# A change to a kernel

A Trainium2 kernel in raw Bass. Each change is traced through the code before it is run; then its result is given, and at the end why.

## The inputs

The reference program's inputs, by name, type and shape:

~~~text
x: float32 [32, 56, 56, 128]
L0_conv_norm1_g: float32 [128]
L0_conv_norm1_b: float32 [128]
L0_conv_qkv_w: float32 [384, 128]
L0_conv_qkv_b: float32 [384]
L0_conv_rel_pos_table: float32 [169, 16]
L0_conv_proj_w: float32 [128, 128]
L0_conv_proj_b: float32 [128]
L0_conv_norm2_g: float32 [128]
L0_conv_norm2_b: float32 [128]
L0_conv_fc1_w: float32 [512, 128]
L0_conv_fc1_b: float32 [512]
L0_conv_fc2_w: float32 [128, 512]
L0_conv_fc2_b: float32 [128]
~~~

## The kernel

This version passes the check below. Parts that the changes do not touch are left out, as marked.

~~~python
from contextlib import ExitStack
import numpy as np
import concourse.bass as bass
from concourse import mybir
F32 = mybir.dt.float32
F16 = mybir.dt.float16
ALU = mybir.AluOpType
ACT = mybir.ActivationFunctionType
AX_X = mybir.AxisListType.X
B, H, W, C = 32, 56, 56, 128
WS, SS = 7, 3
NH = 16
HD = C // NH
HID = 4 * C
CH = HID // C
NW = W // WS
WT = WS * WS
BT = NW * WT
NU = NW // 2
TP = 2 * W
# ... lines 21 to 24 left out
HB = NH // 2
NG, NR = 4, 4
GQ, EQ = 4, 4
HP = 64
MAX_ROW = 3
MASK_ROWS = 2 * WT
BIAS_ROWS = MASK_ROWS + 8
KP = HP + WT
# ... lines 33 to 38 stand in the diff
                      mxq_fixed, own_rows, parts, classes_k, classes_q, spread, out):
    xr = x.rearrange("b h w c -> (b h) w c")
    outr = out.rearrange("b h w c -> (b h) w c")
# ... lines 42 to 46 left out
    with ctx:
        w_p = sb("w_p", [C, C])
        wq_hi, wq_lo, wk_hi, wk_lo, wv_hi, wv_lo = (
            sb(n, [C, C], F16) for n in ("wq_hi", "wq_lo", "wk_hi", "wk_lo", "wv_hi", "wv_lo"))
        w1_hi, w1_lo = (sb(n, [C, HID], F16) for n in ("w1_hi", "w1_lo"))
        w_2 = sb("w_2", [C, CH, C])
        col = sb("col", [C, 7 + CH])
        G1, B1, G2, B2, BQ, BK, BV, BF = range(8)
        proj_b = sb("proj_b", [TP, C])
        fc2_b = sb("fc2_b", [TP, C])
        idn = sb("idn", [C, C])
# ... lines 58 to 60 left out
        bias = sb("bias", [C, 2, HB * WT], F16)
# ... lines 62 to 70 left out
        z1, z2 = x_in, sb("z2", [TP, WS, C])
        yT_hi, yT_lo = ([sb(f"{n}{e}", [C, NW, 2, HP], F16) for e in range(2)] for n in ("yT_hi", "yT_lo"))
        q_hi, q_lo, k_hi, k_lo = (sb(n, [C, NW, 2, WT], F16) for n in ("q_hi", "q_lo", "k_hi", "k_lo"))
# ... lines 74 to 78 left out
        neg_maxT = sb("neg_maxT", [C, 2, WT], F16)
        v_own = sb("v_own", [C, NW, NH, VC])
        probs = sb("probs", [C, 4, NH * WT])
        pv_sb = sb("pv_sb", [C, NG, BT])
        oT_raw = sb("oT_raw", [C, 2, BT])
        sums = sb("sums", [C, 2, WT])
        r_hi, r_lo = (sb(n, [C, 2, WT], F16) for n in ("r_hi", "r_lo"))
# ... lines 86 to 92 stand in the diff
        h_hi, h_lo = (sb(n, [C, WS * TP], F16) for n in ("h_hi", "h_lo"))
        hid = sb("hid", [C, CH, WS * TP])
        y_out = sb("y_out", [TP, WS, C])
        bias_k, bias_q = (hid[:, j, :].rearrange("p (h q) -> p h q", h=NH) for j in range(2))
        part_hi, part_lo = (hid[:, 2, :].bitcast(F16).rearrange("p (a c) -> p a c", a=2)[:, a] for a in range(2))
        w_1, bv_wide = hid[:, 3, 0:HID], hid[:, 3, HID:HID + TP]
        w_q, w_k, w_v, w_vp = (oT_raw[:, k // 3, (k % 3) * C:(k % 3 + 1) * C] for k in range(4))
        strips_k, strips_q = (nc.dram_tensor(n, [WS, NH, (2 * WS - 1) * WS], F32, kind="Internal").ap()
                              for n in ("strips_k", "strips_q"))
# ... lines 102 to 109 stand in the diff
         s_h_lo, s_fc1, s_gelu, s_fc2, s_fin, s_stored, s_bd1, s_bd2, s_zero, s_init, s_initp, s_inita, s_bt,
# ... lines 111 to 117 stand in the diff
                "o_in", "sums_in", "r_sums_ready", "r_high_ready", "r_rest_ready", "r_low_ready",
                "r_rows_in", "r_spread", "oT_ready", "projected", "x_res_loaded", "x_res_biased",
                "x1_ready", "stats2_done", "moments2_done", "var_eps2_done", "rstd2_done",
# ... lines 121 to 124 left out
        N_MX, N_ST, N_NEG, N_O, N_SUM, N_RR = (16 * k for k in (5, 15, 4, 2, 2, 2))
        def v_place(im, b):
            rows_ = slice(HP * im, HP * im + WT)
# ... lines 128 to 134 stand in the diff
            return n > k
        def loads(n, edge):
            return 64 * (n + 1) - 32 * EDGE if edge else 32 * (n + 1)
        def band_dmas(eng, dram, tile, n, edge, store, signal):
            for im in range(2):
                if edge:
                    base = (n - EDGE) * (2 * H) + im * H
                    pieces = ((base + H - WS + SS, 0, WS - SS), (base, WS - SS, SS))
                else:
                    base = (n % PAIRS_OF_IMAGES) * (2 * H) + (n // PAIRS_OF_IMAGES) * WS + SS + im * H
                    pieces = ((base, 0, WS),)
                for row, i0, k in pieces:
                    d = dram[bass.ds(row, k), :, :].rearrange("r w c -> w r c")
                    s = tile[W * im:W * im + W, i0:i0 + k, :]
                    eng.dma_start(d if store else s, s if store else d).then_inc(signal, 16)
# ... lines 150 to 155 left out
        def _(sp):
# ... lines 157 to 162 left out
            for dst, src in ((w_q, wqT), (w_k, wkT), (w_v, wvT), (w_vp, wvpT), (w_p, wpT), (w_1, w1T), (col, cols)):
                sp.dma_start(dst[:, :], src).then_inc(s_w, 16)
            sp.dma_start(w_2[:, :, :], w2T.rearrange("(a p) n -> p a n", p=C)).then_inc(s_w, 16)
            sp.dma_start(proj_b[:, :], rows[0:1, :].to_broadcast([TP, C])).then_inc(s_w, 16)
            sp.dma_start(fc2_b[:, :], rows[1:2, :].to_broadcast([TP, C])).then_inc(s_w, 16)
# ... lines 168 to 179 left out
            def body(t, edge, odd):
                n = t - 1
                if exists(n):
                    if past(n, 0):
                        sp.wait_ge(s_r_lo, n)
                    sp.wait_ge(s_pv_sb, NU * (n + 1))
                    for im in range(2):
                        sp.dma_start(sums[:, im, :], pv_sb[2 + im:C:32, :, :]).then_inc(s_sum_dma, 16)
                    if past(n, 0):
                        sp.wait_ge(s_oT, n)
                    for im in range(2):
                        sp.dma_start(oT_raw[:, im, :], pv_sb[im:C:4, :, :]).then_inc(s_o_dma, 16)
                n = t + 2
                if exists(n) and n != 0:
                    sp.wait_ge(s_t1, n)
                    band_dmas(sp, xr, x_in, n, edge(n), False, s_x)
                n = t
                if exists(n):
                    sp.wait_ge(s_negT, n + 1)
                    for e in range(EQ):
# ... lines 200 to 205 stand in the diff
                        sp.wait_ge(s_spread, n)
                    sp.wait_ge(s_r_lo, n + 1)
                    for k, r_part in enumerate((r_hi, r_lo)):
                        sp.dma_start(r_rows[NH * k:NH * (k + 1), :, :],
                                     r_part[:, :, :].rearrange("p m q -> p (m q)")).then_inc(s_rr_dma, 16)
                n = t + 1
                if exists(n):
                    if past(n, 0):
                        sp.wait_ge(s_rows, NW * n)
# ... lines 215 to 221 stand in the diff
                        sp.dma_start(mx_k[32 * e:32 * (e + 1):4, :, e, :],
                                     k_hi[32 * e:32 * (e + 1), :, :, :].rearrange("c w m q -> c (w m q)")
                                     ).then_inc(s_mx_dma, 16)
                    if past(n, 1):
# ... lines 226 to 232 stand in the diff
                        for e in range(EQ):
# ... lines 234 to 243 stand in the diff
                        sp.wait_ge(s_x1, 2 * n)
                    band_dmas(sp, xr, x_res, n, edge(n), False, s_xres_dma)
            turns(body)
            sp.wait_ge(s_stored, loads(STEPS - 1, True))
        @block.gpsimd
        def _(pool):
            for dst, src in ((idn, ident), (own, own_rows), (is_part, parts), (sel, spread)):
                pool.dma_start(dst[:, :], src).then_inc(s_const, 16)
            pool.dma_start(eye_k[:, :, :, :], eye).then_inc(s_const, 16)
            for e in range(2):
                pool.dma_start(mx_q[e][:, :, :], mxq_fixed[e]).then_inc(s_const, 16)
            nc.gpsimd.memset(half[:, :], -0.5)
            for e in range(2):
# ... lines 257 to 259 left out
                last = nc.gpsimd.memset(st_k[e][:, :, :], 1.0)
            last.then_inc(s_initp, 1)
            def norm(n, s_mom, mv, ve, s_ve, rs, s_rs, mr, s_mr, nm, s_nm, src, z, s_free, s_z):
                pool.wait_ge(s_mom, n + 1)
                nc.gpsimd.tensor_scalar(ve[:, :], mv[:, :, 1], 1.0, EPS, ALU.mult, ALU.add).then_inc(s_ve, 1)
# ... lines 265 to 269 left out
                nc.gpsimd.tensor_scalar(nm[:, :], mr[:, :], -1.0, 0.0, ALU.mult, ALU.add).then_inc(s_nm, 1)
# ... lines 271 to 273 left out
                for i in range(WS):
                    last = nc.gpsimd.tensor_scalar(z[:, i, :], src[:, i, :], rs[:, i:i + 1], nm[:, i:i + 1],
                                                   ALU.mult, ALU.add)
                last.then_inc(s_z, 1)
            def body(t, edge, odd):
                n = t - 1
                if exists(n):
# ... lines 281 to 289 left out
                    nc.gpsimd.tensor_scalar(r_lo[:, :, :], sums[:, :, :], LOW_SCALE, 0.0,
                                            ALU.mult, ALU.add).then_inc(s_r_lo, 1)
                    if n == 0:
                        pool.wait_ge(s_w, 16 * N_W)
                        pool.wait_ge(s_init, 2)
                    pool.wait_ge(s_xres_dma, loads(n, edge(n)))
                    nc.gpsimd.tensor_tensor(x_res[:, :, :], x_res[:, :, :],
                                            proj_b[:, :].unsqueeze(1).to_broadcast([TP, WS, C]),
                                            ALU.add).then_inc(s_xres, 1)
                n = t - 2
                if exists(n):
                    if past(n, 0):
                        pool.wait_ge(s_fin, 2 * n)
                    nc.gpsimd.tensor_tensor(x1_b[:, :, :], x1[:, :, :],
                                            fc2_b[:, :].unsqueeze(1).to_broadcast([TP, WS, C]),
                                            ALU.add).then_inc(s_x1b, 1)
# ... lines 306 to 313 left out
        def _(act):
            act.wait_ge(s_w, 16 * N_W)
            nc.scalar.mul(w_q, w_q, HD ** -0.5).then_inc(s_inita, 1)
            nc.scalar.mul(col[:, BQ:BQ + 1], col[:, BQ:BQ + 1], HD ** -0.5).then_inc(s_inita, 1)
            act.wait_ge(s_inita, 2)
            def load_table(function):
                nc.scalar.activation(scrap[:, :], col[0:1, 0:1], function)
            def exp_pair(n, w):
                if w >= 4 or past(n, 0):
                    act.wait_ge(s_pv, NU * n + w // 2 - 1)
                act.wait_ge(s_st, NW * n + w + 1)
                b = 2 + 2 * (w % 2)
                nc.scalar.activation(probs[0:KP, w % 4, :].rearrange("p (b c) -> p b c", b=2),
                                     ps[0:KP, b:b + 2, 0:HB * WT], ACT.Exp).then_inc(s_exp, 1)
            def copy_pv(n, u):
                act.wait_ge(s_pv, NU * n + u + 1)
                if u == 0 and past(n, 0):
# ... lines 331 to 387 stand in the diff
                if exists(n):
                    if past(n, 0):
                        act.wait_ge(s_pv, NU * n)
                    else:
                        act.wait_ge(s_init, 2)
                    for b in range(2):
                        act.wait_ge(s_v, 2 * n + b + 1)
                        nc.scalar.activation(v_place(1, b), v_made(1, b), ACT.Copy).then_inc(s_vown_b, 1)
# ... lines 396 to 402 stand in the diff
        def _(dve):
            steps = [0]
            def then(ins):
                steps[0] += 1
                ins.then_inc(s_bt, 1)
                dve.wait_ge(s_bt, steps[0])
            def stats(src, st, rows_):
                for i in range(*rows_):
                    last = nc.vector.bn_stats(st[:, i, :], src[:, i, :])
                return last
            def aggregate(n, st, s_st_, mv, s_mv):
                dve.wait_ge(s_st_, n + 1)
                for i in range(WS):
                    last = nc.vector.bn_aggr(mv[:, i, :], st[:, i, :])
                last.then_inc(s_mv, 1)
            def norm1(n, edge):
                dve.wait_ge(s_x, loads(n, edge(n)))
                if past(n, 0):
                    dve.wait_ge(s_z1, n)
                stats(x_in, st1, (0, WS)).then_inc(s_st1, 1)
                aggregate(n, st1, s_st1, mv1, s_ln1)
            nc.vector.memset(hid[:, 0:2, :], 0.0).then_inc(s_zero, 1)
# ... lines 425 to 427 left out
            then(nc.vector.memset(v_own[:, :, :, :], 0.0))
            dve.wait_ge(s_const, 16 * N_CONST)
            dve.wait_ge(s_w, 16 * N_W)
            for im in range(2):
                nc.vector.tensor_copy(v_own[0:KP, :, :, 2 + im].rearrange("p w h -> p (w h)"),
# ... lines 433 to 450 stand in the diff
            then(nc.vector.tensor_tensor(part_lo, flat_k, part_hi, ALU.subtract))
            then(nc.vector.tensor_scalar(part_lo, part_lo, is_part[:, 1:2], None, ALU.mult))
            then(nc.vector.scalar_tensor_tensor(part_hi, part_hi, is_part[:, 0:1], part_lo, ALU.mult, ALU.add))
            nc.vector.tensor_copy(bias[:, :, :].rearrange("p b c -> p (b c)"), part_hi)
            then(nc.vector.tensor_copy(mx_k[:, :, :, :].rearrange("p g e (u k) -> p (g e) u k", k=WT),
# ... lines 456 to 469 stand in the diff
                    dve.wait_ge(s_maxT, n)
                nc.vector.tensor_reduce(
                    neg_max[0:KP, :, :, w].rearrange("p e g -> p g e"),
                    ps[0:KP, 0:2, :].rearrange("p b (g c) -> p (b g) c", g=2)[:, :, 0:EQ * WT].rearrange(
# ... lines 474 to 525 stand in the diff
                    dve.wait_ge(s_spread, n + 1)
                    if past(n, 0):
                        dve.wait_ge(s_proj, 2 * n)
                    dst = oT[:, :, :].rearrange("p i (m c) -> p i m c", m=2)
                    a = oT_raw[:, :, :].rearrange("p m (w i j) -> p m w i j", w=NW, i=WS)
                    r = tokens_of(0)[:, :, 0:2 * WT].rearrange("p w (m i j) -> p m w i j", m=2, i=WS)
                    last_w, kept = NW - 1, WS - SS
# ... lines 533 to 540 left out
                    div(dst[:, :, :, 0:SS], a[:, :, last_w, :, kept:WS].rearrange("p m i j -> p i m j"),
                        r[:, :, last_w, :, kept:WS].rearrange("p m i j -> p i m j")).then_inc(s_oT, 1)
                n = t
                if exists(n):
                    if past(n, 0):
                        dve.wait_ge(s_pv, NU * n)
                    dve.wait_ge(s_v, 2 * n + 1)
                    nc.vector.tensor_copy(v_place(0, 0), v_made(0, 0)).then_inc(s_vown, 1)
                n = t - 1
                if exists(n):
# ... lines 551 to 553 left out
                    for p, (i0, i1) in enumerate(HALVES):
                        dve.wait_ge(s_proj, 2 * n + p + 1)
                        nc.vector.tensor_tensor(x1[:, i0:i1, :], tokens_of(0)[0:TP, i0:i1, :], x_res[:, i0:i1, :],
                                                ALU.add).then_inc(s_x1, 1)
                    dve.wait_ge(s_x1, 2 * (n + 1))
                n = t
                if exists(n):
                    dve.wait_ge(s_v, 2 * n + 2)
                    nc.vector.tensor_copy(v_place(0, 1), v_made(0, 1)).then_inc(s_vown, 1)
                for w in range(NW):
# ... lines 564 to 566 left out
                    if exists(n):
                        if w in (0, 1):
                            stats(x1, st2, (2 * w, 2 * w + 2))
                        if w == 2:
# ... lines 571 to 576 stand in the diff
            mm = nc.tensor.matmul
# ... lines 578 to 591 stand in the diff
                first = (g % 2) * step
                return ps[HP * im:HP * im + WT, bank + g // 2, first:first + EQ * WT].rearrange("p (e q) -> p e q", e=EQ)
            def max_logits(n, w, edge):
                if w == 0:
                    pe.wait_ge(s_mx_dma, N_MX * (n + 1))
# ... lines 597 to 603 stand in the diff
                    for im in range(2):
                        span = slice((2 * w + im) * WT, (2 * w + im + 1) * WT)
                        last = mm(group(im, 0, g, 256), mx_q[edge(n)][:, g, span], mx_k[:, g, :, span],
                                  start=True, stop=True)
                last.then_inc(s_rows, 1)
            def max_transposed(n):
                pe.wait_ge(s_max, NW * (n + 1))
                if past(n, 0):
# ... lines 612 to 636 stand in the diff
                    for g in (2 * b, 2 * b + 1):
                        for im in range(2):
# ... lines 639 to 693 stand in the diff
                    if past(n, 0):
                        pe.wait_ge(s_max, NW * n)
                    for i in range(WS):
                        last = nc.tensor.transpose(tokens_of(0)[:, i, 0:TP], z1[:, i, :], idn[0:TP, 0:TP])
# ... lines 698 to 735 stand in the diff
                        last = mm(tokens_of(0)[:, 4 * b:4 * b + 4, 0:2 * WT], sel[:, :], r_rows[:, 4 * b:4 * b + 4, :],
# ... lines 737 to 755 stand in the diff
                n = t - 1
                if exists(n):
                    pe.wait_ge(s_oT, n + 1)
                    for i0, i1 in HALVES:
# ... lines 760 to 777 stand in the diff
    from concourse.bass_utils import run_bass_kernel_spmd
    p = {k.removeprefix("L0_conv_"): np.asarray(v) for k, v in inputs.items()}
    by_row = np.arange(C).reshape(GQ, EQ, HD).transpose(1, 2, 0).reshape(-1)
    by_quadrant = np.arange(C).reshape(NG, NR, HD).transpose(1, 2, 0).reshape(-1)
# ... lines 782 to 832 left out
~~~

## The check

Each version is built for the chip and then run in the instruction-level simulator with its race detector on. The run must end, and the outputs must be finite and agree with the reference within bounds. A version can fail by a data race, a semaphore race, a deadlock, NaN or inf, wrong values, a read of memory that it has not written, or a refusal by the build. The simulator fills memory that was never written with NaN and refuses most reads of bytes that still belong to an earlier tile.

## Change 1, to the kernel above

~~~diff
--- before.py
+++ after.py
@@ -33,6 +33,8 @@
 VC = 32
 EPS = 1e-5
 HALVES = ((0, 4), (4, 7))
+FC2_PARTS = ((0, 3), (3, 7))
+HT = WS * TP // 2
 W_SCALE = 64.0
 LOW_SCALE = 2048.0
 def swin_block_kernel(nc, x, wqT, wkT, wvT, wvpT, wpT, w1T, w2T, cols, rows, table_k, table_q, ident, eye,
@@ -86,7 +88,6 @@
         r_rows = sb("r_rows", [2 * NH, NW, 2 * WT], F16)
         sel = sb("sel", [2 * NH, C], F16)
         oT = sb("oT", [C, WS, TP])
-        yT = oT[:, :, :].rearrange("p i c -> p (i c)").rearrange("p (m w q) -> p m w q", m=2, w=NW)
         x_res = sb("x_res", [TP, WS, C])
         x1 = sb("x1", [TP, WS, C])
         x1_b = sb("x1_b", [TP, WS, C])
@@ -102,8 +103,9 @@
         ps = ctx.enter_context(nc.psum_tensor("ps", [C, 8, 512], F32))
         def tokens_of(bank):
             return ps[:, bank:bank + 2, :].rearrange("p b (i c) -> p (b i) c", c=C)
-        maxT_ps = ps[:, 7, 3 * C:4 * C]
-        (s_w, s_const, s_x, s_st1, s_ln1, s_ve1, s_rs1, s_mr1, s_nm1, s_z1, s_t1, s_yT, s_qk, s_hi, s_lo,
+        maxT_ps = ps[:, 6, NG * 2 * WT:NG * 2 * WT + KP]
+        bp_ps, sums_ps = ps[0:TP, 6, 0:C], ps[:, 7, 2 * C:4 * C]
+        (s_w, s_const, s_x, s_st1, s_ln1, s_ve1, s_rs1, s_mr1, s_nm1, s_z1, s_t1, s_qk, s_hi, s_lo,
          s_v, s_vown, s_mx_dma, s_rows, s_max, s_maxT, s_negT, s_st_dma, s_neg_dma, s_st, s_exp, s_pv,
          s_pv_sb, s_o_dma, s_sum_dma, s_rsum, s_r_hi, s_r_rest, s_r_lo, s_rr_dma, s_spread, s_oT, s_proj,
          s_xres_dma, s_xres, s_x1, s_st2, s_ln2, s_ve2, s_rs2, s_mr2, s_nm2, s_z2, s_x1b, s_t2, s_h_hi,
@@ -111,7 +113,7 @@
          s_bv, s_bp_mm, s_vown_b, s_y_hi, s_y_lo, s_w_split) = (
             sem(n) for n in (
                 "weights_in", "constants_in", "x_loaded", "stats1_done", "moments1_done", "var_eps1_done",
-                "rstd1_done", "mean_rstd1_done", "neg_mean1_done", "z1_ready", "z1_transposed", "yT_ready",
+                "rstd1_done", "mean_rstd1_done", "neg_mean1_done", "z1_ready", "z1_transposed",
                 "qk_projected", "qk_high_ready", "qk_low_ready", "v_projected", "v_own_ready",
                 "max_operands_in", "max_logits_ready", "max_taken", "max_transposed", "neg_maxT_ready",
                 "core_operands_in", "neg_max_in", "logits_ready", "exp_done", "pv_done", "pv_copied",
@@ -128,7 +130,7 @@
             return v_own[rows_, 4 * b:4 * b + 4, :, :].rearrange("p w h (d s) -> p w h d s", s=4)[:, :, :, :, im]
         def v_made(im, b):
             rows_ = slice(HP * im, HP * im + WT)
-            return ps[rows_, 6 + b, :].rearrange("p (w h d) -> p w h d", w=4, h=NH)
+            return ps[rows_, 7 - b, :].rearrange("p (w h d) -> p w h d", w=4, h=NH)
         def exists(n):
             return 0 <= n < STEPS
         def past(n, k):
@@ -200,6 +202,10 @@
                         row = 32 * e + MAX_ROW
                         sp.dma_start(st_q[odd(0)][row:row + 1, e, :, :].rearrange("p g c -> p (g c)"),
                                      neg_maxT[32 * e:32 * (e + 1), :, :]).then_inc(s_neg_dma, 16)
+                n = t - 3
+                if exists(n):
+                    sp.wait_ge(s_fin, 2 * (n + 1))
+                    band_dmas(sp, outr, y_out, n, edge(n), True, s_stored)
                 n = t - 1
                 if exists(n):
                     if past(n, 0):
@@ -215,7 +221,7 @@
                     else:
                         sp.wait_ge(s_init, 2)
                         sp.wait_ge(s_initp, 1)
-                    sp.wait_ge(s_hi, 4 * (n + 1))
+                    sp.wait_ge(s_hi, 2 * (n + 1))
                     sp.dma_start(mx_q[edge(n)][0:C:4, :, :],
                                  q_hi[:, :, :, :].rearrange("c w m q -> c (w m q)")).then_inc(s_mx_dma, 16)
                     for e in range(EQ):
@@ -226,7 +232,7 @@
                         sp.wait_ge(s_st, NW * (n - 1))
                     if past(n, 0):
                         sp.wait_ge(s_st_dma, N_ST * n)
-                    sp.wait_ge(s_lo, 4 * (n + 1))
+                    sp.wait_ge(s_lo, 2 * (n + 1))
                     for term, (qq, kk) in enumerate(((q_hi, k_hi), (q_hi, k_lo), (q_lo, k_hi))):
                         sp.dma_start(st_k[odd(1)][term:C:4, :, :],
                                      kk[:, :, :, :].rearrange("c w m q -> c (w m q)")).then_inc(s_st_dma, 16)
@@ -234,10 +240,6 @@
                             sp.dma_start(st_q[odd(1)][32 * e + term:32 * (e + 1):4, e, :, :],
                                          qq[32 * e:32 * (e + 1), :, :, :].rearrange("c w m q -> c (w m q)")
                                          ).then_inc(s_st_dma, 16)
-                n = t - 3
-                if exists(n):
-                    sp.wait_ge(s_fin, 2 * (n + 1))
-                    band_dmas(sp, outr, y_out, n, edge(n), True, s_stored)
                 n = t
                 if exists(n):
                     if past(n, 0):
@@ -331,57 +333,62 @@
                     act.wait_ge(s_o_dma, N_O * n)
                     act.wait_ge(s_sum_dma, N_SUM * n)
                 nc.scalar.activation(pv_sb[:, :, 2 * u * WT:2 * (u + 1) * WT],
-                                     ps[:, 6 + u % 2, 0:NG * 2 * WT].rearrange("p (g q) -> p g q", g=NG),
+                                     ps[:, 6, 0:NG * 2 * WT].rearrange("p (g q) -> p g q", g=NG),
                                      ACT.Copy).then_inc(s_pv_sb, 1)
-            def gelu(n, m):
-                c, (i0, i1) = m % CH, HALVES[m // CH]
-                if m % CH == 0 and past(n, 0):
-                    act.wait_ge(s_fc2, 2 * n - 1 + m // CH)
-                act.wait_ge(s_fc1, 2 * CH * n + m + 1)
-                nc.scalar.activation(hid[:, c, i0 * TP:i1 * TP], ps[:, 2 + m % 4, 0:(i1 - i0) * TP],
+            def gelu(n, c):
+                if c == 0 and past(n, 0):
+                    act.wait_ge(s_fc2, 2 * n)
+                act.wait_ge(s_fc1, CH * n + c + 1)
+                bank = 2 + 2 * (c % 2)
+                nc.scalar.activation(hid[:, c, :].rearrange("p (b q) -> p b q", b=2), ps[:, bank:bank + 2, 0:HT],
                                      ACT.Gelu, bias=col[:, BF + c:BF + c + 1], scale=1 / W_SCALE).then_inc(s_gelu, 1)
             def body(t, edge, odd):
+                n = t - 2
+                if exists(n):
+                    act.wait_ge(s_t2, n + 1)
+                    if past(n, 0):
+                        act.wait_ge(s_fc1, CH * n)
+                    nc.scalar.activation(h_hi[:, :].rearrange("p (i c) -> p i c", c=TP),
+                                         tokens_of(2)[:, 0:WS, 0:TP], ACT.Copy).then_inc(s_h_hi, 1)
                 if exists(t - 1):
                     copy_pv(t - 1, NU - 1)
                 n = t + 1
                 if exists(n):
                     act.wait_ge(s_t1, n + 1)
-                    if past(n, 0):
-                        act.wait_ge(s_y_lo, n)
+                    if past(n, 1):
+                        act.wait_ge(s_v, 2 * (n - 1))
+                    else:
+                        act.wait_ge(s_initp, 1)
                     src = tokens_of(0)[:, 0:WS, 0:TP].rearrange("p i (m c) -> p i m c", m=2)
-                    dst = yT[:, :, :, :].rearrange("p m w (i j) -> p m w i j", i=WS)
+                    dst = yT_hi[odd(1)][:, :, :, 0:WT].rearrange("p w m (i j) -> p w m i j", i=WS)
                     last_w = NW - 1
                     kept = WS - SS
                     def put(o, a):
                         return nc.scalar.activation(o, a, ACT.Copy)
                     for im in range(2):
-                        put(dst[:, im, 0:last_w, :, :].rearrange("p w i j -> p i w j"),
+                        put(dst[:, 0:last_w, im, :, :].rearrange("p w i j -> p i w j"),
                             src[:, :, im, SS:SS + last_w * WS].rearrange("p i (w j) -> p i w j", j=WS))
-                    put(dst[:, :, last_w, :, 0:kept].rearrange("p m i j -> p i m j"),
+                    put(dst[:, last_w, :, :, 0:kept].rearrange("p m i j -> p i m j"),
                         src[:, :, :, W - kept:W])
-                    put(dst[:, :, last_w, :, kept:WS].rearrange("p m i j -> p i m j"),
-                        src[:, :, :, 0:SS]).then_inc(s_yT, 1)
-                n = t - 2
-                if exists(n):
-                    act.wait_ge(s_t2, n + 1)
-                    if past(n, 0):
-                        act.wait_ge(s_fc1, 2 * CH * n)
-                    for i0, i1 in HALVES:
-                        nc.scalar.activation(h_hi[:, i0 * TP:i1 * TP].rearrange("p (i c) -> p i c", c=TP),
-                                             tokens_of(2)[:, i0:i1, 0:TP], ACT.Copy).then_inc(s_h_hi, 1)
+                    put(dst[:, last_w, :, :, kept:WS].rearrange("p m i j -> p i m j"),
+                        src[:, :, :, 0:SS]).then_inc(s_y_hi, 1)
+                if exists(t - 2):
+                    load_table(ACT.Gelu)
+                    gelu(t - 2, 0)
+                    gelu(t - 2, 1)
                 n = t + 1
                 if exists(n):
                     if past(n, 0):
                         act.wait_ge(s_mx_dma, N_MX * n)
                         act.wait_ge(s_st_dma, N_ST * n)
-                    for j, (hi, bank, b) in enumerate(((k_hi, 0, BK), (k_hi, 1, BK), (q_hi, 4, BQ), (q_hi, 5, BQ))):
-                        act.wait_ge(s_qk, 4 * n + j + 1)
-                        nc.scalar.activation(hi[:, :, j % 2, :], ps[:, bank, 0:BT].rearrange("p (w q) -> p w q", w=NW), ACT.Identity,
-                                             bias=col[:, b:b + 1]).then_inc(s_hi, 1)
+                    for j, (hi, bank, b) in enumerate(((k_hi, 0, BK), (q_hi, 6, BQ))):
+                        act.wait_ge(s_qk, 2 * n + j + 1)
+                        nc.scalar.activation(hi[:, :, :, :].rearrange("p w m q -> p m w q"),
+                                             ps[:, bank:bank + 2, 0:BT].rearrange("p m (w q) -> p m w q", w=NW),
+                                             ACT.Identity, bias=col[:, b:b + 1]).then_inc(s_hi, 1)
                 if exists(t - 2):
-                    load_table(ACT.Gelu)
-                    for m in range(2 * CH):
-                        gelu(t - 2, m)
+                    gelu(t - 2, 2)
+                    gelu(t - 2, 3)
                 if exists(t):
                     load_table(ACT.Exp)
                 n = t
@@ -396,7 +403,7 @@
                 if exists(t):
                     for w in range(NW):
                         exp_pair(t, w)
-                        if w % 2 and w > 1:
+                        if w % 2 == 0 and w > 0:
                             copy_pv(t, w // 2 - 1)
             turns(body)
         @block.vector
@@ -433,18 +440,18 @@
                                       own[0:KP, im:im + 1].to_broadcast([KP, NW * NH]))
             dve.wait_ge(s_inita, 2)
             dve.wait_ge(s_w_split, 1)
-            then(nc.vector.tensor_tensor(col[:, BQ:BQ + 3], col[:, BQ:BQ + 3], ps[:, 7, 3 * C:3 * C + 3], ALU.add))
+            then(nc.vector.tensor_tensor(col[:, BQ:BQ + 3], col[:, BQ:BQ + 3], sums_ps[:, C:C + 3], ALU.add))
             for ww, w_hi, w_lo in ((w_q, wq_hi, wq_lo), (w_k, wk_hi, wk_lo), (w_v, wv_hi, wv_lo)):
                 then(nc.vector.tensor_scalar(ww, ww, col[:, G1:G1 + 1], None, ALU.mult))
                 then(nc.vector.tensor_copy(w_hi[:, :], ww))
                 then(nc.vector.tensor_tensor(w_lo[:, :], ww, w_hi[:, :], ALU.subtract))
             nc.vector.tensor_scalar(bv_wide, bv_wide, col[:, BV:BV + 1], None, ALU.add).then_inc(s_bv, 1)
             dve.wait_ge(s_bp_mm, 1)
-            then(nc.vector.tensor_tensor(col[:, BF:BF + CH], col[:, BF:BF + CH], ps[:, 7, 2 * C:2 * C + CH], ALU.add))
+            then(nc.vector.tensor_tensor(col[:, BF:BF + CH], col[:, BF:BF + CH], sums_ps[:, 0:CH], ALU.add))
             then(nc.vector.tensor_scalar(w_1, w_1, col[:, G2:G2 + 1], W_SCALE, ALU.mult, ALU.mult))
             then(nc.vector.tensor_copy(w1_hi[:, :], w_1))
             then(nc.vector.tensor_tensor(w1_lo[:, :], w_1, w1_hi[:, :], ALU.subtract))
-            then(nc.vector.tensor_tensor(proj_b[:, :], proj_b[:, :], ps[0:TP, 6, 0:C], ALU.add))
+            then(nc.vector.tensor_tensor(proj_b[:, :], proj_b[:, :], bp_ps, ALU.add))
             dve.wait_ge(s_bd2, 16 * (3 * WS + 2))
             flat_k = hid[:, 0, :]
             then(nc.vector.tensor_copy(part_hi, flat_k))
@@ -456,14 +463,15 @@
                                        bias_q.unsqueeze(2).to_broadcast([C, NH, 2 * NW, WT])))
             nc.vector.tensor_copy(part_lo[:, 0:1], own[:, 0:1]).then_inc(s_init, 2)
             def finish(n, p, edge):
-                i0, i1 = HALVES[p]
-                if p == 0:
+                i0, i1 = FC2_PARTS[p]
+                if p == 1:
                     dve.wait_ge(s_x1b, n + 1)
                     if past(n, 0):
                         dve.wait_ge(s_stored, loads(n - 1, edge(n) and edge(n - 1)))
-                dve.wait_ge(s_fc2, 2 * n + p + 1)
-                nc.vector.tensor_tensor(y_out[:, i0:i1, :], tokens_of(6)[0:TP, i0:i1, :], x1_b[:, i0:i1, :],
-                                        ALU.add).then_inc(s_fin, 1)
+                dve.wait_ge(s_fc2, 2 * n + 2 - p)
+                nc.vector.tensor_tensor(y_out[:, i0:i1, :],
+                                        ps[0:TP, 7, 0:(i1 - i0) * C].rearrange("p (i c) -> p i c", c=C),
+                                        x1_b[:, i0:i1, :], ALU.add).then_inc(s_fin, 1)
             def row_maxima(n, w):
                 dve.wait_ge(s_rows, NW * n + w + 1)
                 if w == 0 and past(n, 0):
@@ -474,52 +482,54 @@
                         "p g (e k) -> p g e k", k=WT),
                     AX_X, ALU.max, negate=True).then_inc(s_max, 1)
             def body(t, edge, odd):
+                n = t - 2
+                if exists(n):
+                    dve.wait_ge(s_h_hi, n + 1)
+                    high, low = (v[:, :].rearrange("p (i c) -> p i c", c=TP) for v in (h_hi, h_lo))
+                    nc.vector.tensor_tensor(low, tokens_of(2)[:, 0:WS, 0:TP], high, ALU.subtract).then_inc(s_h_lo, 1)
                 n = t
                 if exists(n):
                     dve.wait_ge(s_maxT, n + 1)
                     if past(n, 0):
                         dve.wait_ge(s_neg_dma, N_NEG * n)
-                    nc.vector.tensor_copy(neg_maxT[:, :, :],
-                                          maxT_ps.rearrange("p (m q) -> p m q", m=2)[:, :, 0:WT]).then_inc(s_negT, 1)
+                    for im in range(2):
+                        last = nc.vector.tensor_copy(neg_maxT[:, im, :], maxT_ps[:, HP * im:HP * im + WT])
+                    last.then_inc(s_negT, 1)
+                n = t + 1
+                if exists(n):
+                    dve.wait_ge(s_y_hi, n + 1)
+                    src = tokens_of(0)[:, 0:WS, 0:TP].rearrange("p i (m c) -> p i m c", m=2)
+                    high, low = (y[odd(1)][:, :, :, 0:WT].rearrange("p w m (i j) -> p w m i j", i=WS)
+                                 for y in (yT_hi, yT_lo))
+                    last_w, kept = NW - 1, WS - SS
+                    for im in range(2):
+                        nc.vector.tensor_tensor(low[:, 0:last_w, im, :, :].rearrange("p w i j -> p i w j"),
+                                                src[:, :, im, SS:SS + last_w * WS].rearrange("p i (w j) -> p i w j", j=WS),
+                                                high[:, 0:last_w, im, :, :].rearrange("p w i j -> p i w j"), ALU.subtract)
+                    for j0, j1, c0 in ((0, kept, W - kept), (kept, WS, 0)):
+                        last = nc.vector.tensor_tensor(low[:, last_w, :, :, j0:j1].rearrange("p m i j -> p i m j"),
+                                                       src[:, :, :, c0:c0 + j1 - j0],
+                                                       high[:, last_w, :, :, j0:j1].rearrange("p m i j -> p i m j"),
+                                                       ALU.subtract)
+                    last.then_inc(s_y_lo, 1)
                 n = t - 1
                 if exists(n):
                     dve.wait_ge(s_sum_dma, N_SUM * (n + 1))
                     nc.vector.reciprocal(sums[:, :, :], sums[:, :, :]).then_inc(s_rsum, 1)
-                n = t + 1
-                if exists(n):
-                    dve.wait_ge(s_yT, n + 1)
-                    if past(n, 1):
-                        dve.wait_ge(s_v, 2 * (n - 1))
-                    if n < 2:
-                        dve.wait_ge(s_initp, 1)
-                    high, low = (y[odd(1)][:, :, :, 0:WT].rearrange("p w m q -> p m w q") for y in (yT_hi, yT_lo))
-                    flat = yT[:, :, :, :]
-                    nc.vector.tensor_copy(high, flat).then_inc(s_y_hi, 1)
-                    dve.wait_ge(s_y_hi, n + 1)
-                    nc.vector.tensor_tensor(low, flat, high, ALU.subtract).then_inc(s_y_lo, 1)
-                n = t - 2
-                if exists(n):
-                    for p, (i0, i1) in enumerate(HALVES):
-                        dve.wait_ge(s_h_hi, 2 * n + p + 1)
-                        high, low = (v[:, i0 * TP:i1 * TP].rearrange("p (i c) -> p i c", c=TP)
-                                     for v in (h_hi, h_lo))
-                        nc.vector.tensor_tensor(low, tokens_of(2)[:, i0:i1, 0:TP], high,
-                                                ALU.subtract).then_inc(s_h_lo, 1)
-                n = t + 1
-                if exists(n):
-                    for j, (hi, lo, bank, b) in enumerate(((k_hi, k_lo, 0, BK), (k_hi, k_lo, 1, BK),
-                                                           (q_hi, q_lo, 4, BQ), (q_hi, q_lo, 5, BQ))):
-                        dve.wait_ge(s_hi, 4 * n + j + 1)
-                        nc.vector.scalar_tensor_tensor(lo[:, :, j % 2, :], ps[:, bank, 0:BT].rearrange("p (w q) -> p w q", w=NW),
-                                                       col[:, b:b + 1], hi[:, :, j % 2, :],
-                                                       ALU.add, ALU.subtract).then_inc(s_lo, 1)
                 if exists(t - 3):
                     finish(t - 3, 0, edge)
                 n = t + 2
                 if exists(n) and n != 0:
                     norm1(n, edge)
-                if exists(t - 3):
-                    finish(t - 3, 1, edge)
+                n = t + 1
+                if exists(n):
+                    for j, (hi, lo, bank, b) in enumerate(((k_hi, k_lo, 0, BK), (q_hi, q_lo, 6, BQ))):
+                        dve.wait_ge(s_hi, 2 * n + j + 1)
+                        for im in range(2):
+                            last = nc.vector.scalar_tensor_tensor(
+                                lo[:, :, im, :], ps[:, bank + im, 0:BT].rearrange("p (w q) -> p w q", w=NW),
+                                col[:, b:b + 1], hi[:, :, im, :], ALU.add, ALU.subtract)
+                        last.then_inc(s_lo, 1)
                 n = t - 1
                 if exists(n):
                     dve.wait_ge(s_o_dma, N_O * (n + 1))
@@ -571,6 +581,8 @@
                             stats(x1, st2, (4, WS)).then_inc(s_st2, 1)
                         if w == 3:
                             aggregate(n, st2, s_st2, mv2, s_ln2)
+                if exists(t - 2):
+                    finish(t - 2, 1, edge)
             turns(body)
         @block.tensor
         def _(pe):
@@ -578,14 +590,14 @@
             pe.wait_ge(s_w, 16 * N_W)
             pe.wait_ge(s_const, 16 * N_CONST)
             for c in range(CH):
-                mm(ps[:, 7, 2 * C + c:2 * C + c + 1], w_1[:, c * C:(c + 1) * C], col[:, B2:B2 + 1],
+                mm(sums_ps[:, c:c + 1], w_1[:, c * C:(c + 1) * C], col[:, B2:B2 + 1],
                    start=True, stop=True)
             pe.wait_ge(s_inita, 2)
             for c, ww in enumerate((w_q, w_k, w_vp)):
-                last = mm(ps[:, 7, 3 * C + c:3 * C + c + 1], ww, col[:, B1:B1 + 1], start=True, stop=True)
+                last = mm(sums_ps[:, C + c:C + c + 1], ww, col[:, B1:B1 + 1], start=True, stop=True)
             last.then_inc(s_w_split, 1)
             pe.wait_ge(s_bv, 1)
-            mm(ps[0:TP, 6, 0:C], bv_wide[:, :], w_p[:, :], start=True, stop=True).then_inc(s_bp_mm, 1)
+            mm(bp_ps, bv_wide[:, :], w_p[:, :], start=True, stop=True).then_inc(s_bp_mm, 1)
             pe.wait_ge(s_inita, 2)
             pe.wait_ge(s_init, 2)
             def group(im, bank, g, step):
@@ -597,7 +609,7 @@
                     if past(n, 1):
                         pe.wait_ge(s_x1, 2 * (n - 1))
                     else:
-                        pe.wait_ge(s_lo, 4 * n + 2)
+                        pe.wait_ge(s_lo, 2 * n + 1)
                 else:
                     pe.wait_ge(s_max, NW * n + w)
                 for g in range(GQ):
@@ -612,25 +624,24 @@
                     pe.wait_ge(s_pv_sb, NU * n)
                 nc.tensor.transpose(maxT_ps[:, 0:KP], neg_max[0:KP, :, :, :].rearrange("p e g w -> p (e g w)"),
                                     idn[0:KP, 0:KP]).then_inc(s_maxT, 1)
-            def logits(n, w, edge, par, banks):
-                if 0 in banks:
-                    if w == 0:
-                        pe.wait_ge(s_st_dma, N_ST * (n + 1))
-                        pe.wait_ge(s_neg_dma, N_NEG * (n + 1))
-                        if past(n, 1):
-                            pe.wait_ge(s_gelu, 2 * CH * (n - 1) - 2)
-                        elif n == 1:
-                            pe.wait_ge(s_exp, NW - 1)
-                    elif w == 1:
-                        if past(n, 1):
-                            pe.wait_ge(s_gelu, 2 * CH * (n - 1))
-                        else:
-                            pe.wait_ge(s_lo, 4 * (n + 2))
-                    else:
-                        pe.wait_ge(s_exp, NW * n + w - 1)
+            def logits(n, w, edge, par):
+                if w == 0:
+                    pe.wait_ge(s_st_dma, N_ST * (n + 1))
+                    pe.wait_ge(s_neg_dma, N_NEG * (n + 1))
+                    if past(n, 1):
+                        pe.wait_ge(s_gelu, CH * (n - 1) - 1)
+                    elif n == 1:
+                        pe.wait_ge(s_exp, NW - 1)
+                elif w == 1:
+                    if past(n, 1):
+                        pe.wait_ge(s_gelu, CH * (n - 1))
+                    elif n == 1:
+                        pe.wait_ge(s_exp, NW)
+                else:
+                    pe.wait_ge(s_exp, NW * n + w - 1)
                 kind = 2 * edge(n) + (w == NW - 1)
                 bank = 2 + 2 * (w % 2)
-                for b in banks:
+                for b in range(2):
                     for im in range(2):
                         mm(ps[HP * im:HP * (im + 1), bank + b, 0:HB * WT], eye_k[0:BIAS_ROWS, kind, im, :],
                            bias[0:BIAS_ROWS, b, :], start=True, stop=False)
@@ -639,55 +650,63 @@
                             span = slice((2 * w + im) * WT, (2 * w + im + 1) * WT)
                             last = mm(group(im, bank, g, EQ * WT), st_k[par][:, g, span], st_q[par][:, :, g, span],
                                       start=False, stop=(g % 2 == 1))
-                if 1 in banks:
-                    last.then_inc(s_st, 1)
+                last.then_inc(s_st, 1)
             def pv(n, u):
                 pe.wait_ge(s_exp, NW * n + 2 * u + 2)
-                if u < 2:
-                    pe.wait_ge(s_vown, 2 * n + u + 1)
-                    pe.wait_ge(s_vown_b, 2 * n + u + 1)
+                if u == 0:
+                    pe.wait_ge(s_vown, 2 * n + 2)
+                    pe.wait_ge(s_vown_b, 2 * n + 2)
                 else:
-                    pe.wait_ge(s_pv_sb, NU * n + u - 1)
+                    pe.wait_ge(s_pv_sb, NU * n + u)
                 for w in (2 * u, 2 * u + 1):
                     for h in range(NH):
                         g, r = h // NR, h % NR
                         first = (2 * g + w % 2) * WT
-                        last = mm(ps[32 * r:32 * r + VC, 6 + u % 2, first:first + WT],
+                        last = mm(ps[32 * r:32 * r + VC, 6, first:first + WT],
                                   v_own[0:KP, w, h, :], probs[0:KP, w % 4, h * WT:(h + 1) * WT], start=True, stop=True)
                 last.then_inc(s_pv, 1)
-            def fc1(n, m):
-                c, (i0, i1) = m % CH, HALVES[m // CH]
-                if m < 2:
-                    pe.wait_ge(s_h_lo, 2 * n + m + 1)
-                if m in (2, 3) and exists(n + 3):
-                    pe.wait_ge(s_lo, 4 * (n + 3) + m + 1)
-                if m >= 4:
-                    pe.wait_ge(s_gelu, 2 * CH * n + m - 3)
+            def fc1(n, c):
+                if c == 0:
+                    pe.wait_ge(s_h_lo, n + 1)
+                elif c == 1 and exists(n + 1):
+                    pe.wait_ge(s_exp, NW * (n + 2))
+                elif c > 1:
+                    pe.wait_ge(s_gelu, CH * n + c - 1)
+                bank = 2 + 2 * (c % 2)
                 for k, (ww, hh) in enumerate(((w1_hi, h_hi), (w1_hi, h_lo), (w1_lo, h_hi))):
-                    last = mm(ps[:, 2 + m % 4, 0:(i1 - i0) * TP], ww[:, c * C:(c + 1) * C], hh[:, i0 * TP:i1 * TP],
-                              start=(k == 0), stop=(k == 2))
+                    for b in range(2):
+                        last = mm(ps[:, bank + b, 0:HT], ww[:, c * C:(c + 1) * C], hh[:, b * HT:(b + 1) * HT],
+                                  start=(k == 0), stop=(k == 2))
                 last.then_inc(s_fc1, 1)
-            def fc2(n, i0, i1):
-                for p, (first, end) in enumerate(HALVES):
-                    if i0 == first:
-                        if exists(n + 2):
-                            pe.wait_ge(s_pv_sb, NU * (n + 3) - 1 + p)
-                        else:
-                            pe.wait_ge(s_fin, 2 * n - 1 + p)
-                        if p == 1 and exists(n + 3):
-                            pe.wait_ge(s_negT, n + 4)
-                        pe.wait_ge(s_gelu, 2 * CH * n + CH * (p + 1))
-                for i in range(i0, i1):
-                    for c in range(CH):
-                        last = mm(tokens_of(6)[0:TP, i, :], hid[:, c, i * TP:(i + 1) * TP], w_2[:, c, :],
-                                  start=(c == 0), stop=(c == CH - 1))
-                    if i + 1 in (HALVES[0][1], HALVES[1][1]):
-                        last.then_inc(s_fc2, 1)
+            def fc2(n, p, i):
+                first, end = FC2_PARTS[p]
+                if i == first and p == 1:
+                    pe.wait_ge(s_gelu, CH * (n + 1))
+                    if exists(n + 2):
+                        pe.wait_ge(s_vown, 2 * (n + 2) + 1)
+                        pe.wait_ge(s_vown_b, 2 * (n + 2) + 1)
+                    elif n > 0:
+                        pe.wait_ge(s_fin, 2 * n)
+                if i == first and p == 0:
+                    pe.wait_ge(s_fin, 2 * n + 1)
+                for c in range(CH):
+                    last = mm(ps[0:TP, 7, (i - first) * C:(i - first + 1) * C], hid[:, c, i * TP:(i + 1) * TP], w_2[:, c, :],
+                              start=(c == 0), stop=(c == CH - 1))
+                if i == end - 1:
+                    last.then_inc(s_fc2, 1)
             def body(t, edge, odd):
+                n = t - 2
+                if exists(n):
+                    pe.wait_ge(s_z2, n + 1)
+                    if exists(t - 1):
+                        pe.wait_ge(s_exp, NW * t - 1)
+                    else:
+                        pe.wait_ge(s_gelu, CH * n)
+                    for i in range(WS):
+                        last = nc.tensor.transpose(tokens_of(2)[:, i, 0:TP], z2[:, i, :], idn[0:TP, 0:TP])
+                    last.then_inc(s_t2, 1)
                 if exists(t - 1):
                     pv(t - 1, NU - 1)
-                if exists(t - 3):
-                    fc2(t - 3, 0, 2)
                 n = t + 1
                 if exists(n):
                     pe.wait_ge(s_z1, n + 1)
@@ -698,38 +717,32 @@
                     last.then_inc(s_t1, 1)
                 if exists(t):
                     max_transposed(t)
-                n = t - 2
-                if exists(n):
-                    pe.wait_ge(s_z2, n + 1)
-                    if not exists(t - 1):
-                        pe.wait_ge(s_gelu, 2 * CH * n)
-                    for i in range(WS):
-                        last = nc.tensor.transpose(tokens_of(2)[:, i, 0:TP], z2[:, i, :], idn[0:TP, 0:TP])
-                    last.then_inc(s_t2, 1)
                 if exists(t - 3):
-                    fc2(t - 3, 2, 4)
+                    for i in range(*FC2_PARTS[0]):
+                        fc2(t - 3, 0, i)
+                if exists(t - 2):
+                    fc1(t - 2, 0)
+                    fc1(t - 2, 1)
                 n = t + 1
                 if exists(n):
-                    pe.wait_ge(s_y_hi, n + 1)
+                    pe.wait_ge(s_y_lo, n + 1)
                     high, low = ([y[odd(1)][:, :, im, 0:WT] for im in range(2)] for y in (yT_hi, yT_lo))
-                    for w_hi, w_lo, bank in ((wk_hi, wk_lo, 0), (wq_hi, wq_lo, 4)):
-                        for im in range(2):
-                            mm(ps[:, bank + im, 0:BT], w_hi[:, :], high[im], start=True, stop=False)
-                            mm(ps[:, bank + im, 0:BT], w_lo[:, :], high[im], start=False, stop=False)
-                        if bank == 0:
-                            pe.wait_ge(s_y_lo, n + 1)
-                        for im in range(2):
-                            mm(ps[:, bank + im, 0:BT], w_hi[:, :], low[im], start=False, stop=True).then_inc(s_qk, 1)
+                    for w_hi, w_lo, bank in ((wk_hi, wk_lo, 0), (wq_hi, wq_lo, 6)):
+                        if bank == 6 and exists(t):
+                            pe.wait_ge(s_negT, t + 1)
+                        if bank == 6 and exists(t - 3):
+                            pe.wait_ge(s_fin, 2 * (t - 3) + 2)
+                        for k, (ww, yy) in enumerate(((w_hi, high), (w_hi, low), (w_lo, high))):
+                            for im in range(2):
+                                last = mm(ps[:, bank + im, 0:BT], ww[:, :], yy[im], start=(k == 0), stop=(k == 2))
+                        last.then_inc(s_qk, 1)
                 if exists(t - 2):
-                    for m in range(4):
-                        fc1(t - 2, m)
-                if exists(t - 3):
-                    fc2(t - 3, 4, WS)
+                    fc1(t - 2, 2)
                 n = t - 1
                 if exists(n):
                     pe.wait_ge(s_rr_dma, N_RR * (n + 1))
                     if exists(t + 1):
-                        pe.wait_ge(s_lo, 4 * (t + 1) + 2)
+                        pe.wait_ge(s_lo, 2 * (t + 1) + 1)
                     elif not exists(t):
                         pe.wait_ge(s_x1, 2 * n)
                     for b in range(2):
@@ -737,19 +750,19 @@
                                   start=True, stop=True)
                     last.then_inc(s_spread, 1)
                 if exists(t - 2):
-                    for m in range(4, 2 * CH):
-                        fc1(t - 2, m)
+                    fc1(t - 2, 3)
                 n = t
                 if exists(n):
-                    pe.wait_ge(s_negT, n + 1)
+                    if exists(t + 1):
+                        pe.wait_ge(s_lo, 2 * (t + 2))
+                    else:
+                        pe.wait_ge(s_negT, t + 1)
+                        if exists(t - 3):
+                            pe.wait_ge(s_fin, 2 * (t - 3) + 2)
                     for b in range(2):
-                        if exists(t - 3):
-                            pe.wait_ge(s_fin, 2 * (t - 3) + b + 1)
-                        elif n > 0:
-                            pe.wait_ge(s_pv_sb, NU * n - 1 + b)
                         for w in range(4 * b, 4 * b + 4):
                             for part, (yy, ww) in enumerate(((yT_hi, wv_hi), (yT_lo, wv_hi), (yT_hi, wv_lo))):
-                                last = mm(ps[:, 6 + b, (w % 4) * C:(w % 4 + 1) * C],
+                                last = mm(ps[:, 7 - b, (w % 4) * C:(w % 4 + 1) * C],
                                           yy[odd(0)][:, w, :, :].rearrange("p m q -> p (m q)"), ww[:, :],
                                           start=(part == 0), stop=(part == 2))
                         last.then_inc(s_v, 1)
@@ -760,18 +773,15 @@
                         for i in range(i0, i1):
                             last = mm(tokens_of(0)[0:TP, i, :], oT[:, i, :], w_p[:, :], start=True, stop=True)
                         last.then_inc(s_proj, 1)
-                for u in range(NU):
+                for w in range(NW):
                     if exists(t):
-                        logits(t, 2 * u, edge, odd(0), (0, 1))
-                        logits(t, 2 * u + 1, edge, odd(0), (0,))
+                        logits(t, w, edge, odd(0))
+                        if w % 2 == 0 and w > 0:
+                            pv(t, w // 2 - 1)
+                    if exists(t - 2) and w % 2:
+                        fc2(t - 2, 1, FC2_PARTS[1][0] + w // 2)
                     if exists(t + 1):
-                        max_logits(t + 1, 2 * u, edge)
-                    if exists(t):
-                        logits(t, 2 * u + 1, edge, odd(0), (1,))
-                        if u > 0:
-                            pv(t, u - 1)
-                    if exists(t + 1):
-                        max_logits(t + 1, 2 * u + 1, edge)
+                        max_logits(t + 1, w, edge)
             turns(body)
 def kernel(**inputs):
     from concourse import bacc
~~~

### Trace

1. Hunks, in order.
- Constants: `FC2_PARTS=((0,3),(3,7))`, `HT=392`.
- The `yT` view over `oT` goes.
- PSUM views: `maxT_ps` moves to bank 6 from column 392, `bp_ps` is in bank 6, `sums_ps` in bank 7.
- `s_yT` and its name go.
- `v_made` uses bank `7 - b`.
- SP: the store of t-3 moves ahead of the `r_rows` DMAs; `s_hi`/`s_lo` count 2 per step.
- ACT: `copy_pv` uses bank 6 only, `gelu` takes two banks, `h_hi` comes first, `y_hi` is written straight from PSUM, gelus surround the q/k copies.
- DVE: `sums_ps`/`bp_ps`, `finish` split and re-ordered, `h_lo`, `y_lo` and `lo` moved.
- PE: init products, max/logits waits, `pv` in bank 6, `fc1` over two banks, `fc2` in bank 7, q in 6–7, v in 7–6, new order.

2. Shapes. 4·2·49 = 392 and KP = 113, so `maxT_ps` ends at 505 of 512. HT·2 = 784 = WS·TP. `fc2` part 1 has 4·128 = 512 columns, part 0 has 384; part 1 is issued at w = 1, 3, 5, 7, giving i = 3..6, with 7 as `end`. The copy into `neg_maxT` reads columns 0:49 and 64:113 of 113. Each matmul output stays in one bank; multi-bank accesses are ACT and DVE reads. The DVE operations take one PSUM input each, with at most three free dims. All legal.

3. Semaphore lists. `s_yT` leaves the variable tuple and `"yT_ready"` leaves the names, so positions agree. Only ACT now increments `s_y_hi`, once a step; `y_lo` is once a step on DVE. `s_qk`, `s_hi` and `s_lo` are two a step, `s_h_hi`/`s_h_lo` one, `s_fc1`/`s_gelu` CH = 4. No printed wait keeps an old multiple: SP uses `2 * (n + 1)`, PE `2 * (t + 2)`, ACT `CH * n + c + 1`.

4. Can ACT overwrite `yT_hi` too early? `act.wait_ge(s_v, 2 * (n - 1))` for n > 1 means v(n-2), the earlier tenant of that parity, is done. For n = 0, 1 it waits `s_initp`, which protects the padding. DVE dropped both waits, but `dve.wait_ge(s_y_hi, n + 1)` follows ACT's, so `yT_lo` inherits them. PE's k product into banks 0–1 waits `s_y_lo`, after both readers of the transposes.

5. Banks 2–5. At t, the z2 transposes write 2–3 after `s_exp >= 8t-1`, which is exp w = 6 of t-1, the last user of 2–3; w = 7 reads 4–5. `fc1` c = 0 waits `s_h_lo`; c = 1 waits `s_exp >= 8(n+2) = 8t`; c = 2 and 3 wait for gelu 0 and 1. Logits(t,0) waits `CH*(t-1)-1`, for t = 2 this is 3: gelus 0, 1, 2 of n = 0. Logits w = 1 waits 4. For n = 1 they wait exp 7 and 8. At the tail, t = STEPS+1, the transposes wait `s_gelu >= CH*n`, every gelu of n-1, so banks 4–5 are free as well. No opening there.

6. Bank 6 over one step t: pv(t-1,3), copy, maxT(t), `negT`, q(t+1), `lo`, v(t) b = 1, then pv(t,0..2). pv(t-1,3) waits `s_pv_sb >= 4(t-1)+3`, copy u = 2. `max_transposed` waits `s_pv_sb >= 4t`. q waits `s_negT, t + 1`; v waits `s_lo, 2*(t+2)`, or `s_negT` on the last step. pv u = 0 waits both v counters at 2n+2. At t = 0 maxT follows q(0): `s_max >= 8` comes from DVE work issued after the q `lo` reads on a strict FIFO queue, so those reads are over. Closed.

7. Bank 7: fc2(t-3,0), finish, q(t+1) im = 1, v(t) b = 0, fc2(t-2,1), finish. fc2 part 0 waits `s_fin >= 2n+1`, which is finish(n,1) because part 1 is first now (`2 * n + 2 - p`). q waits `s_fin, 2*(t-3)+2`. v waits q's `s_lo`. fc2 part 1 waits `s_vown` and `s_vown_b` at 2t+1, exactly b = 0 from both readers. At t = STEPS it waits `s_fin >= 2n`. At t = 2 there is no t-3, and v(1) was read before pv(1,0), earlier on PE.

8. Banks 0–1: t1(t+1) waits `s_max >= 8(t+1)`; k follows `s_y_lo`; spread waits `s_lo >= 2(t+1)+1`, the k half; projection waits `s_oT`; max_logits(t+1) waits `s_x1 >= 2t`, or k's `lo` for n = 0, 1. On t = STEPS-1 spread has no such wait, but `max_transposed` already waited all of `s_max`. Each tenant is released.

9. Does the pv pipeline in one bank deadlock? PE at w = 2 runs logits(2), then pv(0), needing exp 0 and 1. ACT runs exp 2, then copy 0. At w = 4 pv(1) needs exps 0–3 and copy 0; exp 4 needs `s_pv >= 1`. At w = 6 pv(2) needs exps 0–5 and copy 1; ACT's exp 6 needs `s_pv >= 2`. Logits(7) needs exp 5. pv(3) and copy 3 open the next step; ACT's `h_hi` before copy 3 needs only the z2 transposes, which PE issues before pv(3). No cycle.

10. Cycle through the head of step t? PE: z2 transposes, pv 3, t1, maxT, fc2(t-3,0), fc1 0–1, qk, fc1 2, spread, fc1 3, v. DVE: `h_lo`, `negT`, `y_lo`, reciprocal, finish(t-3,0), norm1, `lo`. ACT: `h_hi`, copy 3, `y_hi`, gelu 0–1, `hi`, gelu 2–3. The reciprocal needs SP's sums DMA, SP's first work, after copy 3. finish(t-3,0) needs fc2, whose own wait was met at the end of step t-1. q's wait on `s_fin` therefore points only to earlier DVE work. gelu 0 needs `s_fc2 >= 2(t-2)`, met by fc2(t-3,0) before fc1 0. Gelu 3 needs fc1 3, behind spread, which needs SP's `r_rows`; those now follow the store, which needs finish(t-3,0), already reachable. Pool's r chain is partly left out; its printed tail needs only `s_xres_dma` from the preceding step.

11. `y_out` and `x1_b`. finish(t-2,1), last on DVE, waits `s_x1b >= t-1` and the stores of t-3; SP issues that store in step t after `s_fin >= 2(t-2)`. Pool's add for t-2 waits the same `s_fin`, produced mid-step t by finish(t-3,0), so the old `x1_b` is fully read. finish part 0 needs no new waits as part 1 preceded it. `hid` is safe: gelu c = 0 waits all of the previous fc2.

12. Startup: `sums_ps` columns 0–3 and 128–130 match the DVE reads; `start=True` clears bits, not data, as the Trainium skill's PSUM page says, so the earlier columns survive. `bp_ps` is read before `s_init`, which precedes q(0). ACT and DVE share v banks on different quadrants (partitions 0–48 against 64–112), which that page states do not collide.

13. Weighing. Every re-homed bank has its last reader named by a wait, and no wait cycle was found. Riskiest access is fc2 part 1 writing bank 7 amid the logits loop, closed by `pe.wait_ge(s_vown_b, 2 * (n + 2) + 1)` with its DVE twin. The left-out Pool lines and `turns` remain unseen. The forecast is a pass.

Verdict before the run: it passes the check (chance of passing: 86 in 100).

### Result

The version passed the check. It also gave the right result on a Trainium2 chip.

## Why change 1 passed

A near version failed with a data race:

~~~text
PsumBankConflict: PSUM bank conflict (core 0): Activation READ(ps) and the earlier PE WRITE(ps) both use PSUM bank 7, partitions 0-31, and nothing orders them: the earlier instruction is PE instruction #1033 and engine Activation is only synchronized with PE instructions through #1012.
Prior Instruction I-33797 :  PE Matmult out=[dt.float32@ps_set+3840:[[4096, 112], [1, 128]]] in=[dt.float32@w_2_set:[[512, 128], [1, 128]], dt.float32@hid_set+560:[[3136, 128], [1, 112]]] start_tensor_calc=True stop_tensor_calc=False tile_size=(128, 128) tile_position=(0, 0) 
[cut]
~~~

From that version to this one:

~~~diff
--- before.py
+++ after.py
@@ -334,5 +334,5 @@
                     act.wait_ge(s_sum_dma, N_SUM * n)
                 nc.scalar.activation(pv_sb[:, :, 2 * u * WT:2 * (u + 1) * WT],
-                                     ps[:, 6 + u % 2, 0:NG * 2 * WT].rearrange("p (g q) -> p g q", g=NG),
+                                     ps[:, 6, 0:NG * 2 * WT].rearrange("p (g q) -> p g q", g=NG),
                                      ACT.Copy).then_inc(s_pv_sb, 1)
             def gelu(n, c):
~~~

The likeliest place to break is the PV copy. `pv` now writes only bank 6, through `ps[32 * r:32 * r + VC, 6, first:first + WT]`, while bank 7 goes to fc2 during the logits loop. The copy must read the bank that `pv` filled, and `ps[:, 6, 0:NG * 2 * WT]` does. Its wait on `s_pv` then orders write before read. Within a step the next `pv` waits `s_pv_sb, NU * n + u`, which orders read before overwrite.

The near version kept `6 + u % 2`, so odd `u` read bank 7. The message's write starts at element 3840 = 7·512 + 256, with `hid` offset 560 = 5·112. That is fc2 part 1 at i = 5, c = 0, issued at w = 5. The read is likely `copy_pv(t, 1)`, which waits only for `pv(t, 1)` on PE. Counting supports it: after `pv(t, 1)` PE issues 8 max-logit matmuls and 12 logit matmuls, and the fc2 write is the 21st, as #1033 is to #1012.

The message supplies the rule: two engines on one bank and quadrant with nothing ordering them. The PSUM page agrees and calls a real overlap a hardware error. That the odd copies would also hold wrong data is not run.

The trace in hindsight. The forecast was right. Steps 6 and 9 decided it: they place the copy in bank 6 and follow `pv` and `copy_pv` through `s_pv` and `s_pv_sb`. Step 7 covers bank 7's remaining users.

Step 9 is false in "needs only the z2 transposes": after the first step `h_hi` also has `act.wait_ge(s_fc1, CH * n)`, met by earlier PE work.

Step 10 is false in "needs only `s_xres_dma`": for n == 0 that tail also waits `s_w` and `s_init`. Neither changes the outcome.

Step 10 leaned on the partly omitted Pool chain, and the whole trace on the omitted `turns`; the pass settles both doubts for the simulated run, and the separate chip run gave the right result.

To carry over. When a PSUM result moves from alternating banks to one fixed bank and the freed bank gets a new writer, check that every reader's bank expression moved too, because a wait on its old semaphore does not order it against writes that the new writer issues after the old producer.
